# A change to a kernel

A Trainium2 kernel in raw Bass. Each change is traced through the code before it is run; then its result is given, and at the end why.

## The inputs

From the reference program:

~~~python
kernel_name = 'mk_decoder_preln_d4_seqx_r8_e7a077'
~~~

The reference program's inputs, by name, type and shape:

~~~text
x: float32 [8, 256, 128]
ctx_1024: float32 [8, 256, 128]
mask_Bx1xSxS2_ff0: float32 [8, 1, 256, 256]
L0_attn_w_attn: float32 [384, 128]
L0_attn_b_attn: float32 [384]
L0_attn_la_attn: float32 [32, 128]
L0_attn_lb_attn: float32 [384, 32]
L0_attn_w_proj: float32 [128, 128]
L0_attn_b_proj: float32 [128]
L0_attn_la_proj: float32 [32, 128]
L0_attn_lb_proj: float32 [128, 32]
L0_xattn_Wq: float32 [128, 128]
L0_xattn_bq: float32 [128]
L0_xattn_Wk: float32 [128, 128]
L0_xattn_bk: float32 [128]
L0_xattn_Wv: float32 [128, 128]
L0_xattn_bv: float32 [128]
L0_xattn_Wo: float32 [128, 128]
L0_xattn_bo: float32 [128]
L0_ffn_w_gate: int32 [384, 128]
L0_ffn_w_up: int32 [384, 128]
L0_ffn_w_down: int32 [128, 384]
L1_attn_Wq: float32 [128, 128]
L1_attn_Wk: float32 [128, 128]
L1_attn_Wv: float32 [128, 128]
L1_attn_Wo: float32 [128, 128]
L1_xattn_Wgq: float32 [64, 128]
L1_xattn_bgq: float32 [64]
L1_xattn_Wgk: float32 [64, 128]
L1_xattn_bgk: float32 [64]
L1_xattn_w_gate: float32 []
L1_xattn_b_gate: float32 []
L1_xattn_Wh: float32 [128, 128]
L1_xattn_bh: float32 [128]
L1_ffn_gate_w: float32 [8, 128]
L1_ffn_w1: float32 [8, 128, 512]
L1_ffn_w2: float32 [8, 512, 128]
L2_attn_Wq: float32 [128, 128]
L2_attn_Wk: float32 [128, 128]
L2_attn_Wv: float32 [128, 128]
L2_attn_Wo: float32 [128, 128]
L2_xattn_Wq: float32 [128, 128]
L2_xattn_Wk: float32 [128, 128]
L2_xattn_Wv: float32 [128, 128]
L2_ffn_gate_w: float32 [16, 128]
L2_ffn_w1: float32 [16, 128, 256]
L2_ffn_w2: float32 [16, 256, 128]
L3_xattn_wo_w: float32 [128, 128]
L3_xattn_wo_b: float32 [128]
L3_ffn_router_w: float32 [8, 128]
L3_ffn_expert_gate: float32 [8, 128, 256]
L3_ffn_expert_up: float32 [8, 128, 256]
L3_ffn_expert_down: float32 [8, 256, 128]
L3_ffn_shared_gate: float32 [128, 256]
L3_ffn_shared_up: float32 [128, 256]
L3_ffn_shared_down: float32 [256, 128]
~~~

## The kernel

This version passes the check below. Parts that the changes do not touch are left out, as marked.

~~~python
from contextlib import ExitStack
from dataclasses import dataclass
import numpy as np
import concourse.bass as bass
from concourse import mybir
F32 = mybir.dt.float32
BF16 = mybir.dt.bfloat16
I32 = mybir.dt.int32
U32 = mybir.dt.uint32
ALU = mybir.AluOpType
ACT = mybir.ActivationFunctionType
AX = mybir.AxisListType
P = 128
B, S, D = 8, 256, 128
TPB = S // P
NT = B * TPB
# ... lines 17 to 28 left out
        self.sem, self.n = sem, n
# ... lines 30 to 40 left out
    def step(self, ins):
        ins.then_inc(self.count.sem, 1)
        self.k += 1
        self.eng.wait_ge(self.count.sem, self.count.now(self.b, self.k))
# ... lines 45 to 64 left out
        self.ctxT = sb("ctx_T", [P, NT * P])
# ... lines 66 to 72 left out
        self.identb = sb("identb", [P, P], BF16)
        self.ones_row = sb("ones_row", [1, S])
        self.bias = sb("bias_rows", [1, 4, P])
# ... lines 76 to 88 left out
def load_and_turn(nc, mem, w, dram):
    with ExitStack() as ctx:
# ... lines 91 to 93 left out
        def sem(name):
            return sems(name)
# ... lines 96 to 114 left out
        built, turned, moved_act, moved_dve = sem("ident_built"), sem("turned"), sem("moved_by_act"), sem("moved_by_dve")
# ... lines 116 to 284 left out
                    nc.vector.tensor_scalar(w["rows4"][:, j:j + 1], kind[:, 0, 0:1], 8.0 * j, None, ALU.is_equal)
# ... lines 286 to 364 left out
def quad_heads(nc, mem, w, name, layers, *, scale, wq_rot=None, wk_rot=None, loads=(), clear=()):
    GROUPS, ITEMS, SLOT, RING = 3, 12, 32, 8
    MOST = -LEAST
    rope = wq_rot is not None
    biased = layers[0].bo is not None
    NB = B * len(layers)
    LAST = ITEMS * NB
# ... lines 372 to 375 left out
    with ExitStack() as ctx:
# ... lines 377 to 381 left out
        def sem(n):
            return sems(f"{name}_{n}")
        h, hT = sb("h", [P, TPB, D]), sb("hT", [P, 2, S])
        qT, kT, km = sb("qT", [P, 3, S]), sb("kT", [P, 3, S]), sb("km", [P, 3, 4, S])
        turned = sb("roped", [P, 4, S]) if rope else None
# ... lines 387 to 389 left out
        raw, yT = sb("raw", [P, 2, S]), sb("yT", [P, 2, S])
        wo_rows = sb("wo_rows", [P, len(layers), 2, P])
        out_bias = sb("out_bias", [P, len(layers), D]) if biased else None
        psS, psE = [ps(f"psS{r}") for r in range(4)], [ps(f"psE{i}") for i in range(2)]
        psO, psM = ps("psO"), ps("psM")
        O = psO[:].rearrange("p (a q) -> p a q", a=2)
        scales, consts, centred, s_bn, s_rstd = sem("scales"), sem("consts"), sem("centred"), sem("stats_done"), sem("scale_ready")
        s_rows, s_rows_kept, s_biased = sem("out_rows"), sem("out_rows_kept"), sem("x_biased")
        s_h, s_turn, s_hT = sem("h_ready"), sem("h_turned"), sem("hT_ready")
        s_q, s_qT, s_k, s_kT, s_km = sem("q_projected"), sem("qT_ready"), sem("k_projected"), sem("kT_ready"), sem("k_masked")
# ... lines 400 to 402 left out
        s_raw, s_den, s_ln, s_rec = sem("raw_ready"), sem("sums_spread"), sem("log_ready"), sem("reciprocal_ready")
        s_yT, s_out, s_x = sem("yT_ready"), sem("out_done"), sem("x_done")
        s_rq, s_rk = sem("q_roped"), sem("k_roped")
        chain = sem("dve_chain")
        def place(i):
# ... lines 408 to 423 left out
        with nc.Block() as block:
            if loads:
                @block.sync
                def _(sp):
                    for dst, src in loads:
                        sp.dma_start(dst, src).then_inc(w["late"], 16)
                    for dst, src in clear:
                        sp.dma_start(dst, src).then_inc(w["zeroed"], 16)
            @block.gpsimd
            def _(pool):
                def next_h(b):
# ... lines 435 to 442 left out
                    rstd = mem.rstd[:, x_tiles(b)].unsqueeze(2).to_broadcast([P, TPB, D])
# ... lines 444 to 446 left out
                def combine(b):
                    pool.wait_ge(s_rq, b + 1)
                    if b >= 3:
                        pool.wait_ge(s_score, ITEMS * (b - 2))
                    nc.gpsimd.tensor_tensor(qT[:, b % 3, :], turned[:, 0, :], turned[:, 1, :], ALU.add).then_inc(s_qT, 1)
                    pool.wait_ge(s_rk, b + 1)
                    if b >= 3:
                        pool.wait_ge(s_km, b - 2)
# ... lines 455 to 460 stand in the diff
                        last = nc.gpsimd.tensor_scalar(km[:, b % 3, j, :], kT[:, b % 3, :], w["rows4"][:, j:j + 1], None, ALU.mult)
                    last.then_inc(s_km, 1)
                def add_bias(b):
                    pool.wait_ge(s_rows_kept, len(layers))
                    pool.wait_ge(s_h, b + 1)
                    at = mem.x[:, x_tiles(b), :]
                    nc.gpsimd.tensor_tensor(at, at, out_bias[:, b // B, :].unsqueeze(1).to_broadcast([P, TPB, D]), ALU.add).then_inc(s_biased, 1)
                def divide(b):
# ... lines 469 to 512 stand in the diff
                        pe.wait_ge(s_v, b)
                    for t in range(TPB):
                        last = nc.tensor.transpose(psM[:, t * P:(t + 1) * P], h[:, t, :], mem.ident[:])
                    last.then_inc(s_turn, 1)
                def source(b):
                    return mem.ctxT[:, b % B * S:(b % B + 1) * S] if of(b).cross else hT[:, b % 2, :]
                def queries(b):
                    pe.wait_ge(s_hT, b + 1)
                    nc.tensor.matmul(psM[:, 0:S], of(b).wq, hT[:, b % 2, :], start=True, stop=True)
                    if rope:
                        nc.tensor.matmul(psM[:, S:2 * S], wq_rot, hT[:, b % 2, :], start=True, stop=True).then_inc(s_q, 1)
                    else:
                        nc.tensor.matmul(psM[:, S:2 * S], of(b).wk, source(b), start=True, stop=True).then_inc(s_q, 1)
                def keys(b):
                    pe.wait_ge(s_rq, b + 1)
                    nc.tensor.matmul(psM[:, 0:S], of(b).wk, hT[:, b % 2, :], start=True, stop=True)
                    nc.tensor.matmul(psM[:, S:2 * S], wk_rot, hT[:, b % 2, :], start=True, stop=True).then_inc(s_k, 1)
                def values(b):
                    if rope:
                        pe.wait_ge(s_rk, b + 1)
                    else:
                        pe.wait_ge(s_qT, b + 1)
                        pe.wait_ge(s_kT, b + 1)
# ... lines 536 to 539 left out
                def score(group):
# ... lines 541 to 543 left out
                    if g == 0:
                        pe.wait_ge(s_km, b + 1)
# ... lines 546 to 552 left out
                def turn_exp(i):
# ... lines 554 to 556 left out
                    else:
                        pe.wait_ge(s_rows_kept, len(layers))
# ... lines 559 to 561 left out
                def weigh(b, r):
# ... lines 563 to 565 left out
                    if r == 0 and b >= 1:
                        pe.wait_ge(s_x, b)
# ... lines 568 to 578 left out
                def spread_sums(b):
                    pe.wait_ge(s_raw, b + 1)
                    nc.tensor.matmul(psO[:], w["spread"][:], raw[:], start=True, stop=True).then_inc(s_den, 1)
                def project(b):
                    pe.wait_ge(s_yT, b + 1)
                    for t in range(TPB):
                        for a in range(2):
# ... lines 586 to 610 stand in the diff
                            weigh(b - 1, 0)
                        if n == 1 and b > 0:
                            weigh(b - 1, 1)
                        if n == 2 and b > 0:
                            weigh(b - 1, 2)
# ... lines 616 to 622 stand in the diff
                        if n == (8 if rope else 7) and b + 2 < NB:
                            values(b + 2)
                        if n == 10 and b > 0:
                            project(b - 1)
                        if n == 11 and b + 3 < NB:
                            turn(b + 3)
# ... lines 629 to 635 stand in the diff
                act.preload_act_table_set("natural_log_exp_and_others")
# ... lines 637 to 647 stand in the diff
                    act.wait_ge(scales, 3 + b)
                    nc.scalar.activation(mem.rstd[:, x_tiles(b)], mem.lnv[:, x_tiles(b)], ACT.Exp, scale=-0.5).then_inc(s_rstd, 1)
                def keep_qk(b):
                    act.wait_ge(s_q, b + 1)
                    if b >= 3:
                        act.wait_ge(s_score, ITEMS * (b - 2))
                        act.wait_ge(s_km, b - 2)
                    for dst, at, bias, done in ((kT, psM[:, S:2 * S], of(b).bk, s_kT), (qT, psM[:, 0:S], of(b).bq, s_qT)):
                        if bias is None:
                            nc.scalar.copy(dst[:, b % 3, :], at).then_inc(done, 1)
                        else:
                            nc.scalar.activation(dst[:, b % 3, :], at, ACT.Identity, bias=w["bias_cols"][:, bias:bias + 1]).then_inc(done, 1)
                def exponent(i):
                    act.wait_ge(s_red, i + 1)
                    n = 512 // pieces(i)
                    for j in range(pieces(i)):
                        at = e[:, i % RING, j * n:(j + 1) * n]
                        last = nc.scalar.activation(at, at, ACT.Exp, bias=neg[:, i % RING, j:j + 1], scale=-1.0)
                    last.then_inc(s_exp, 1)
                def keep(i):
                    b, _, r = place(i)
                    act.wait_ge(s_et, i + 1)
                    if b >= 1:
                        act.wait_ge(s_pv, 4 * (b - 1) + r + 1)
                    nc.scalar.copy(kept_at(i), turned_exp(i)).then_inc(s_kept_act, 1)
                def invert(b):
                    act.wait_ge(s_den, b + 1)
                    if b >= 1:
                        act.wait_ge(s_out, b)
# ... lines 677 to 702 stand in the diff
                        dve.wait_ge(s_vp, b - 1)
                    nc.vector.tensor_copy(hT[:, b % 2, :], psM[:, 0:S]).then_inc(s_hT, 1)
                def rotate(b):
                    dve.wait_ge(s_q, b + 1)
                    if b >= 1:
                        dve.wait_ge(s_qT, b)
                    nc.vector.tensor_tensor(turned[:, 0:2, :], psM[:].rearrange("p (a s) -> p a s", a=2), w["rope"][:],
                                            ALU.mult).then_inc(s_rq, 1)
                def rotate_keys(b):
                    dve.wait_ge(s_k, b + 1)
                    if b >= 1:
# ... lines 714 to 720 stand in the diff
                    nc.vector.tensor_copy(v[:, b % 3, :].rearrange("p (g e) -> p g e", e=SLOT)[:, :, 0:HD],
                                          psM[:, 0:S].rearrange("p (g e) -> p g e", e=HD)).then_inc(s_v, 1)
                def reduce(i):
                    b, g, r = place(i)
# ... lines 725 to 729 left out
                    for j in range(pieces(i)):
                        at = slice(j * n, (j + 1) * n)
                        last = nc.vector.tensor_tensor_reduce(out=e[:, i % RING, at], in0=psS[r][:, at], in1=hidden, scale=-scale, scalar=MOST,
                                                              op0=ALU.add, op1=ALU.min, accum_out=neg[:, i % RING, j:j + 1])
                    last.then_inc(s_red, 1)
                def keep(i):
                    b, _, r = place(i)
                    dve.wait_ge(s_et, i + 1)
                    if b >= 1:
                        dve.wait_ge(s_pv, 4 * (b - 1) + r + 1)
                    nc.vector.tensor_copy(kept_at(i), turned_exp(i)).then_inc(s_kept_dve, 1)
                def keep_raw(b):
                    dve.wait_ge(s_pv, 4 * (b + 1))
                    if b >= 1:
                        dve.wait_ge(s_yT, b)
                    nc.vector.tensor_copy(raw[:], O).then_inc(s_raw, 1)
                def settle_x(b):
                    if biased:
                        dve.wait_ge(s_biased, b + 1)
# ... lines 749 to 754 stand in the diff
                    steps.step(last)
                    for t in range(TPB):
# ... lines 757 to 778 stand in the diff
                    if n == 10 and b + 2 < NB and rope:
# ... lines 780 to 790 stand in the diff
    MOST = -LEAST
    with ExitStack() as ctx:
# ... lines 793 to 797 left out
        def sem(n):
            return sems(f"{name}_{n}")
        h, qT, km = sb("h", [P, TPB, D]), sb("qT", [P, 3, S]), sb("km", [P, 2, 4, S])
# ... lines 801 to 804 left out
        raw, yT = sb("raw", [P, 2, S]), sb("yT", [P, 2, S])
        wo_rows, out_bias, proj = sb("wo_rows", [P, 2, P]), sb("out_bias", [P, D]), sb("proj", [P, TPB, D])
        psS, psE = [ps(f"psS{r}") for r in range(4)], [ps(f"psE{i}") for i in range(2)]
        psO, psM = ps("psO"), ps("psM")
        O = psO[:].rearrange("p (a q) -> p a q", a=2)
        scales, consts, centred = sem("scales"), sem("consts"), sem("centred")
        s_rows, s_rows_kept = sem("out_rows"), sem("out_rows_kept")
        s_mask = [sem("even_mask_loaded"), sem("odd_mask_loaded")]
        s_h, s_turn, s_hT, s_km, s_v = sem("h_ready"), sem("h_turned"), sem("hT_ready"), sem("k_masked"), sem("v_ready")
# ... lines 814 to 820 stand in the diff
                eng.wait_ge(s_kept_dve, i // 2 + 1)
            else:
                eng.wait_ge(s_kept_act, i // 2 + 1)
        def place(i):
# ... lines 825 to 828 left out
        def kept_at(i):
            b, r, t, pair = place(i)
            return probs[:, r, 2 * pair:2 * pair + 2, :, t * P:(t + 1) * P]
        def turned(i):
            return psE[i % 2][:].rearrange("p (j u q) -> p j u q", j=2, u=2)
        with nc.Block() as block:
# ... lines 835 to 841 left out
            def _(pool):
                def next_h(b):
# ... lines 844 to 853 left out
                def keep_v(b):
                    if b >= 2:
                        pool.wait_ge(s_pv, 4 * (b - 1))
                    pool.wait_ge(consts, 3)
                    nc.gpsimd.tensor_copy(v[:, b % 2, :].rearrange("p (g e) -> p g e", e=SLOT)[:, :, 0:HD],
                                          mem.ctx[:, b * TPB:(b + 1) * TPB, :].rearrange("p t (h e) -> p (t h) e", e=HD)).then_inc(s_v, 1)
                def keys(b):
                    if b >= 2:
                        pool.wait_ge(s_score, ITEMS * (b - 1))
                    for j in range(4):
                        last = nc.gpsimd.tensor_scalar(km[:, b % 2, j, :], mem.ctxT[:, b * S:(b + 1) * S], w["rows4"][:, j:j + 1], None, ALU.mult)
                    last.then_inc(s_km, 1)
# ... lines 866 to 875 stand in the diff
                    at = v[:, i, :].rearrange("p (g e) -> p g e", e=SLOT)
                    nc.gpsimd.memset(at[:, :, HD:VW], 1.0).then_inc(consts, 1)
                keep_v(0)
                keep_v(1)
                next_h(2)
                for b in range(B):
                    if b + 3 < B:
                        next_h(b + 3)
                    if 2 <= b + 1 < B:
                        keep_v(b + 1)
                    if b > 0:
# ... lines 887 to 895 stand in the diff
                        last = nc.tensor.matmul(psO[:, (a + 1) * P:(a + 2) * P], w["place"][:, a, :], wo, start=True, stop=True)
                    last.then_inc(s_rows, 1)
                def turn(b):
                    pe.wait_ge(s_h, b + 1)
                    if b >= 1:
                        pe.wait_ge(s_hT, b)
                    for t in range(TPB):
                        last = nc.tensor.transpose(psM[:, t * P:(t + 1) * P], h[:, t, :], mem.ident[:])
                    last.then_inc(s_turn, 1)
                def score(group):
# ... lines 906 to 908 left out
                    if group % GROUPS == 0:
                        pe.wait_ge(s_km, b + 1)
                        pe.wait_ge(s_hT, b + 1)
                    for r in range(4):
                        _, _, t, pair = place(4 * group + r)
                        rows = slice(32 * r, 32 * r + 32)
                        nc.tensor.matmul(psS[r][:], qT[rows, b % 3, t * P:(t + 1) * P], km[rows, b % 2, 2 * pair:2 * pair + 2, :],
                                         start=True, stop=True).then_inc(s_score, 1)
                def turn_exp(i):
# ... lines 918 to 920 left out
                    for c in range(4):
                        last = nc.tensor.transpose(psE[i % 2][:, c * P:(c + 1) * P], e[:, i % RING, c * P:(c + 1) * P], mem.ident[:])
                    last.then_inc(s_et, 1)
                def weigh(b, r):
                    half, odd = divmod(r, 2)
                    wait_kept(pe, ITEMS * b + ITEMS - 4 + r)
# ... lines 927 to 933 stand in the diff
                        for j in range(4):
                            at = (u * H + 4 * r + j) * SLOT - 16 * odd
# ... lines 936 to 938 left out
                def spread_sums(b):
                    pe.wait_ge(s_raw, b + 1)
                    nc.tensor.matmul(psO[:], w["spread"][:], raw[:], start=True, stop=True).then_inc(s_den, 1)
                def project(b):
                    pe.wait_ge(s_yT, b + 1)
                    for t in range(TPB):
                        for a in range(2):
                            last = nc.tensor.matmul(psO[:, t * P:(t + 1) * P], yT[:, a, t * P:(t + 1) * P], wo_rows[:, a, :],
# ... lines 947 to 952 stand in the diff
                for b in range(B):
                    for n in range(ITEMS):
                        i = ITEMS * b + n
                        g, r = divmod(n, 4)
                        if r == 1 and i + 3 < LAST:
                            score(i // 4 + 1)
# ... lines 959 to 967 left out
                        if n == 8 and b + 2 < B:
                            turn(b + 2)
                        if n == 12 and b > 0:
                            project(b - 1)
# ... lines 972 to 978 stand in the diff
                act.preload_act_table_set("natural_log_exp_and_others")
                nc.scalar.activation(mem.lnv[:], mem.mv[:, :, 1], ACT.Ln, bias=mem.eps[:]).then_inc(scales, 1)
                act.wait_ge(scales, 1)
                nc.scalar.activation(mem.rstd[:], mem.lnv[:], ACT.Exp, scale=-0.5).then_inc(scales, 1)
                act.wait_ge(s_rows, 1)
                nc.scalar.copy(out_bias[:], psO[:, 0:D])
                nc.scalar.copy(wo_rows[:], psO[:, P:3 * P].rearrange("p (a n) -> p a n", a=2)).then_inc(s_rows_kept, 1)
                def keep_h(b):
                    act.wait_ge(s_turn, b + 1)
                    if b >= 3:
                        act.wait_ge(s_score, ITEMS * (b - 2))
                    nc.scalar.copy(qT[:, b % 3, :], psM[:, 0:S]).then_inc(s_hT, 1)
# ... lines 991 to 996 left out
                def keep(i):
                    b, r, _, _ = place(i)
                    act.wait_ge(s_et, i + 1)
                    if b >= 1:
                        act.wait_ge(s_pv, 4 * (b - 1) + r + 1)
                    nc.scalar.copy(kept_at(i), turned(i)).then_inc(s_kept_act, 1)
                def keep_raw(b):
                    act.wait_ge(s_pv, 4 * (b + 1))
                    if b >= 1:
                        act.wait_ge(s_yT, b)
                    nc.scalar.copy(raw[:], O).then_inc(s_raw, 1)
                def invert(b):
                    act.wait_ge(s_den, b + 1)
                    if b >= 1:
                        act.wait_ge(s_out, b)
# ... lines 1012 to 1031 left out
            def _(dve):
                steps = Chain(dve, Count(chain, 0))
                def reduce(i):
# ... lines 1035 to 1039 left out
                    for j in range(2):
                        last = nc.vector.tensor_tensor_reduce(out=e[:, i % RING, j * S:(j + 1) * S], in0=psS[r][:, j * S:(j + 1) * S],
# ... lines 1042 to 1044 left out
                def keep(i):
                    b, r, _, _ = place(i)
                    dve.wait_ge(s_et, i + 1)
                    if b >= 1:
                        dve.wait_ge(s_pv, 4 * (b - 1) + r + 1)
                    nc.vector.tensor_copy(kept_at(i), turned(i)).then_inc(s_kept_dve, 1)
# ... lines 1051 to 1059 stand in the diff
                        last = nc.vector.bn_stats(mem.stats[:, t, :], mem.x[:, b * TPB + t, :])
                    steps.step(last)
# ... lines 1062 to 1078 stand in the diff
    LAST = STEPS * B
    with ExitStack() as ctx:
# ... lines 1081 to 1085 left out
        def sem(n):
            return sems(f"{name}_{n}")
        h = sb("h", [P, TPB, D])
        hT = sb("hT", [P, 2, S])
        qT, kT = sb("qT", [P, 3, S]), sb("kT", [P, 3, S])
# ... lines 1091 to 1094 left out
        raw, late, rest, yT = sb("raw", [P, 2, S]), sb("raw_late", [P, 2, P]), sb("rest", [P, 2, S]), sb("yT", [P, 2, S])
        left = sb("left", [P, 2, P])
        wo_rows, wv_nat, wv_rows = sb("wo_rows", [P, 2, P]), sb("wv_nat", [P, P]), sb("wv_rows", [P, 2, P])
        psL = [ps(f"psL{i}") for i in range(6)]
        psO, psM = ps("psO"), ps("psM")
        scales, consts = sem("scales"), sem("consts")
        s_rows, s_rows_kept, s_vrows, s_vrows_kept = sem("out_rows"), sem("out_rows_kept"), sem("v_rows"), sem("v_rows_kept")
        s_h, s_turn, s_hT = sem("h_ready"), sem("h_turned"), sem("hT_ready")
        s_q, s_qT, s_kT, s_qm = sem("qk_projected"), sem("qT_ready"), sem("kT_ready"), sem("q_masked")
# ... lines 1104 to 1106 left out
        s_raw, s_den, s_late, s_rest, s_left = (sem("raw_ready"), sem("sums_spread"), sem("late_sums_spread"), sem("rest_ready"),
                                                sem("left_ready"))
        s_yT, s_out, s_x = sem("yT_ready"), sem("out_done"), sem("x_done")
        shares = sem("early_share")
        chain = sem("dve_chain")
        def place(s):
# ... lines 1113 to 1116 left out
        def bank(s, a):
            return psL[2 * (s % 3) + a]
        with nc.Block() as block:
            @block.gpsimd
            def _(pool):
# ... lines 1122 to 1126 left out
                def variants(b):
                    pool.wait_ge(s_qT, b + 1)
                    if b >= 3:
                        pool.wait_ge(s_z, 2 * STEPS * (b - 2))
                    for j in range(4):
                        last = nc.gpsimd.tensor_scalar(qm[:, b % 3, j, :], qT[:, b % 3, :], w["rows4"][:, j:j + 1], None, ALU.mult)
                    last.then_inc(s_qm, 1)
# ... lines 1134 to 1152 left out
            def _(pe):
                def warm(n):
                    for _ in range(n):
                        nc.tensor.matmul(psL[5][:], mem.identb[:], mem.identb[:].unsqueeze(1).to_broadcast([P, 4, P]), start=True, stop=True)
                def out_rows():
                    nc.tensor.transpose(psL[5][:, 0:P], wv, mem.ident[:])
                    for a in range(2):
                        last = nc.tensor.matmul(psL[5][:, (a + 1) * P:(a + 2) * P], w["place"][:, a, :], wo, start=True, stop=True)
                    last.then_inc(s_rows, 1)
                def value_rows():
                    pe.wait_ge(s_rows_kept, 1)
                    nc.tensor.matmul(psL[4][:, 0:S], wv_nat[:], w["place"][:], start=True, stop=True).then_inc(s_vrows, 1)
                def turn(b):
# ... lines 1166 to 1173 left out
                def queries(b):
                    pe.wait_ge(s_hT, b + 1)
                    nc.tensor.matmul(psM[:, 0:S], wq, hT[:, b % 2, :], start=True, stop=True)
                    nc.tensor.matmul(psM[:, S:2 * S], wk, hT[:, b % 2, :], start=True, stop=True).then_inc(s_q, 1)
                def values(b):
                    pe.wait_ge(s_qT, b + 1)
                    pe.wait_ge(s_kT, b + 1)
                    for t in range(TPB):
                        last = nc.tensor.matmul(psM[:, t * P:(t + 1) * P], hT[:, b % 2, t * P:(t + 1) * P], wv, start=True, stop=True)
                    last.then_inc(s_vp, 1)
# ... lines 1184 to 1315 left out
            def _(act):
# ... lines 1317 to 1320 left out
                def keep_h(b):
                    act.wait_ge(s_turn, b + 1)
                    if b >= 2:
                        act.wait_ge(s_vt, b - 1)
                    nc.scalar.copy(hT[:, b % 2, :], psM[:, 0:S]).then_inc(s_hT, 1)
                def keep_qk(b):
                    act.wait_ge(s_q, b + 1)
                    if b >= 3:
                        act.wait_ge(s_z, 2 * STEPS * (b - 2))
                        act.wait_ge(s_qm, b - 2)
                    nc.scalar.mul(qT[:, b % 3, :], psM[:, 0:S], scale).then_inc(s_qT, 1)
                    nc.scalar.copy(kT[:, b % 3, :], psM[:, S:2 * S]).then_inc(s_kT, 1)
# ... lines 1333 to 1383 left out
            def _(dve):
# ... lines 1385 to 1387 left out
                def next_h(b):
# ... lines 1389 to 1395 left out
                def keep_v(b):
                    dve.wait_ge(s_vp, b + 1)
                    if b >= 3:
                        dve.wait_ge(s_pv, 4 * (b - 2))
                    nc.vector.tensor_copy(v[:, b % 3, :].rearrange("p (g e) -> p g e", e=SLOT)[:, :, 0:HD],
                                          psM[:, 0:S].rearrange("p (g e) -> p g e", e=HD)).then_inc(s_v, 1)
# ... lines 1402 to 1470 left out
        def sem(n):
            return sems(f"{name}_{n}")
        h, hT = sb("h", [P, HB, TPB, D]), sb("hT", [P, TB, S])
        if causal:
            qT, kT, v = sb("qT", [P, 2, S]), sb("kT", [P, 2, S]), sb("v", [P, 3, TPB, D])
# ... lines 1476 to 1480 left out
        psT, psQ, psV, psE = ps("psT"), ps("psQ"), ps("psV"), ps("psE")
        psS, psG = [ps("psS0"), ps("psS1")], ps("psG") if gnosis else None
        psO = [ps("psO")] if gnosis else [ps("psO0"), ps("psO1")]
# ... lines 1484 to 1488 left out
        s_et, s_eT, s_pv, s_rec = sem("e_turned"), sem("eT_ready"), sem("pv_done"), sem("reciprocal_ready")
        s_quarter = sem("quarter_ready")
        s_y, s_yt, s_yT, s_out, s_x = sem("y_ready"), sem("y_turned"), sem("yT_ready"), sem("out_done"), sem("x_done")
        s_bn, s_bias, s_bias_kept, s_biased = sem("stats_chain"), sem("bias_spread"), sem("bias_kept"), sem("x_biased")
        def queries(b):
            return qT[:, b % 2, :] if causal else hT[:, b % TB, :]
        def keys(b):
            return kT[:, b % 2, :] if causal else hT[:, b % TB, :] if dilated else mem.ctxT[:, b * S:(b + 1) * S]
        def values(b, k):
            return v[:, b % 3, k, :] if causal else h[:, b % HB, k, :] if dilated else mem.ctx[:, b * TPB + k, :]
# ... lines 1499 to 1509 left out
                def turn(b):
                    pe.wait_ge(s_h, b + 1)
                    if b >= 1:
                        pe.wait_ge(s_hT, b)
                    for t in range(TPB):
                        last = nc.tensor.transpose(psT[:, t * P:(t + 1) * P], h[:, b % HB, t, :], mem.ident[:])
                    last.then_inc(s_turn, 1)
# ... lines 1517 to 1710 left out
                def keep_v(b):
                    dve.wait_ge(s_proj, b + 1)
                    if b >= 3:
                        dve.wait_ge(s_pv, b - 2)
                    nc.vector.tensor_copy(v[:, b % 3, :, :], psV[:, 0:S].rearrange("p (t d) -> p t d", t=TPB)).then_inc(s_v, 1)
# ... lines 1716 to 1742 left out
                def divide(b):
                    dve.wait_ge(s_pv, b + 1)
                    if b >= 2:
                        dve.wait_ge(s_yt, b - 1)
                    nc.vector.tensor_tensor(y[:, b % 2, :, :], psO[0][:, 0:S].rearrange("p (t d) -> p t d", t=TPB),
                                            rec[:, b % 2, :].unsqueeze(2).to_broadcast([P, TPB, D]), ALU.mult).then_inc(s_y, 1)
# ... lines 1749 to 1806 left out
        def sem(n):
            return sems(f"{name}_{n}")
# ... lines 1809 to 1813 left out
        s_up, s_act, s_hid, s_down, s_x, s_bn = (sem(n) for n in ("up_done", "act_done", "hidden_ready", "down_done", "x_done", "stats_done"))
# ... lines 1815 to 1866 left out
                def keep_h(c):
                    act.wait_ge(s_turned, c + 1)
                    nc.scalar.copy(hT[:, c * WIDE:(c + 1) * WIDE], psT[c % 2][:]).then_inc(s_hT, 1)
# ... lines 1870 to 1919 left out
def turn_and_route(nc, mem, w, name, gate, n, logits, hT=None, h_all=None):
# ... lines 1921 to 1928 left out
        def sem(name_):
            return sems(f"{name}_{name_}")
# ... lines 1931 to 1962 left out
                def turn(c):
                    pe.wait_ge(s_h, c + 1)
                    for t in range(CHUNK):
                        last = nc.tensor.transpose(psT[c][:, t * P:(t + 1) * P], h_all[:, c * CHUNK + t, :], mem.ident[:])
                    last.then_inc(s_turned, 1)
# ... lines 1968 to 1980 left out
        def sem(n):
            return sems(f"{name}_{n}")
# ... lines 1983 to 1990 left out
        chain, e_done, turned, back_turned = sem("chain"), sem("exp_done"), sem("rows_turned"), sem("marks_turned")
# ... lines 1992 to 2049 left out
        def sem(n):
            return sems(f"{name}_{n}")
# ... lines 2052 to 2058 left out
        s_wide, s_gate, s_put, s_out, s_x, s_bn = sem("widened"), sem("gates_wide"), sem("put_ready"), sem("out_done"), sem("x_done"), sem("stats_done")
# ... lines 2060 to 2201 left out
        def sem(n):
            return sems(f"{name}_{n}")
# ... lines 2204 to 2208 left out
        total, rank, at, fits = sb("total", [P, CHUNK]), sb("rank", [P, 2, CHUNK]), sb("at", [P, 2, CHUNK]), sb("fits", [P, 2, CHUNK])
# ... lines 2210 to 2338 left out
        def sem(n):
            return sems(f"{name}_{n}")
# ... lines 2341 to 2349 left out
        s_x, s_bn, s_side = sem("x_done"), sem("stats_done"), sem("side_kept")
# ... lines 2351 to 2498 left out
        def sem(n):
            return sems(f"{name}_{n}")
        wide = [P, NT, E]
        top, key, equal, one = sb("top", [P, NT, 1]), sb("key", [P, NT, 1]), sb("equal", wide), sb("onehot", wide)
        score, rank = sb("score", [P, NT]), sb("rank", [P, NT, 1])
        before = [sb(f"ahead{i}", [P, 8 + NT, E]) for i in range(2)]
# ... lines 2505 to 2520 left out
        s_turned, s_xT, s_back, s_x, s_out = (sem(n) for n in ("rows_turned", "rowsT_ready", "rows_back", "x_done", "stored"))
# ... lines 2522 to 2760 left out
def decoder(nc, dram, out):
    with ExitStack() as ctx:
        def sb(name, shape, dt=F32):
            return ctx.enter_context(nc.sbuf_tensor(name, shape, dt))
        mem = Mem(nc, ctx)
# ... lines 2766 to 2773 left out
        w["rope"] = sb("rope_cos_sin", [P, 2, S])
# ... lines 2775 to 2790 left out
        w["rows4"], w["low4"], w["sel4"] = sb("quad_rows", [P, 4]), sb("low_rows", [P, 1]), sb("quad_sel", [P, 4, P], BF16)
        w["bias_cols"] = sb("bias_columns", [P, 6])
        w["place"], w["spread"] = sb("place_rows", [P, 2, P]), sb("spread_sums", [P, P])
# ... lines 2794 to 2804 left out
        w["late"] = ctx.enter_context(nc.semaphore("experts_loaded"))
# ... lines 2806 to 2816 left out
        keep = int(2.0 * S / 8)
        with nc.sbuf_tensor("h1", [P, NT, D], F32) as h_all, nc.sbuf_tensor("logits1", [P, NT, 8], F32) as logits, \
                nc.sbuf_tensor("place1", [P, TPB, B * 8], F32) as place, nc.sbuf_tensor("place_rows1", [B * 8, S], BF16) as place_rows, \
                nc.sbuf_tensor("gate_rows1", [B * 8, S], F32) as gate_rows:
# ... lines 2821 to 2829 left out
        with nc.sbuf_tensor("h2", [P, 2, NT, ROW2], F32) as rows:
# ... lines 2831 to 2834 left out
        with nc.sbuf_tensor("hT3", [P, NT * P], F32) as hT, nc.sbuf_tensor("h3", [P, NT, ROW3], F32) as rows, \
                nc.sbuf_tensor("logits3", [P, NT, 8], F32) as logits:
# ... lines 2837 to 2869 left out
~~~

## The check

Each version is built for the chip and then run in the instruction-level simulator with its race detector on. The run must end, and the outputs must be finite and agree with the reference within bounds. A version can fail by a data race, a semaphore race, a deadlock, NaN or inf, wrong values, a read of memory that it has not written, or a refusal by the build. The simulator fills memory that was never written with NaN and refuses most reads of bytes that still belong to an earlier tile. The race detector takes semaphore waits and drains, with what follows from them, as order. Queue order serves between TensorE's matmuls and transposes, except in the row-tile case below; on another engine it does not order a compute instruction's write after an earlier compute instruction's read, whatever the distance. It also counts as data races, when nothing orders them, two engines on one PSUM bank and 32-partition quadrant, reads included; two matmuls from different row tiles of one tiling mode into one bank and quadrant; and two Pool instructions in which different Q7 cores both read or both write the same 16 partitions, the cores being counted from each operand's start partition. A wait on an engine's compute instruction covers its earlier compute instructions. Most reads of SBUF or PSUM bytes last written under another tensor's name are refused, padding included.

## Change 1, to the kernel above

~~~diff
--- before.py
+++ after.py
@@ -455,6 +455,8 @@
                     nc.gpsimd.tensor_tensor(kT[:, b % 3, :], turned[:, 2, :], turned[:, 3, :], ALU.add).then_inc(s_kT, 1)
                 def variants(b):
                     pool.wait_ge(s_kT, b + 1)
+                    if b == 1:
+                        pool.wait_ge(s_km, 1)
                     if b >= 3:
                         pool.wait_ge(s_score, ITEMS * (b - 2))
                     for j in range(4):
@@ -469,44 +471,44 @@
                     pool.wait_ge(s_rec, b + 1)
                     nc.gpsimd.tensor_tensor(yT[:], yT[:], raw[:], ALU.mult).then_inc(s_yT, 1)
                 next_h(0)
-                next_h(1)
                 nc.gpsimd.memset(v[:], 0.0).then_inc(consts, 1)
                 pool.wait_ge(consts, 1)
                 for i in range(3):
                     at = v[:, i, :].rearrange("p (g e) -> p g e", e=SLOT)
                     nc.gpsimd.memset(at[:, :, HD:VW], 1.0).then_inc(consts, 1)
-                for b in range(2):
-                    if rope:
-                        combine(b)
-                    variants(b)
-                    next_h(b + 2)
+                next_h(1)
+                next_h(2)
+                if rope:
+                    combine(1)
+                variants(1)
+                next_h(3)
                 for b in range(NB):
+                    if b + 2 < NB and rope:
+                        combine(b + 2)
+                    if b > 0 and rope:
+                        divide(b - 1)
                     if b + 2 < NB:
-                        if rope:
-                            combine(b + 2)
                         variants(b + 2)
                     if biased:
                         add_bias(b)
-                    if b > 0:
+                    if b > 0 and not rope:
                         divide(b - 1)
                     if b + 4 < NB:
                         next_h(b + 4)
-                divide(NB - 1)
             @block.tensor
             def _(pe):
                 def warm(n):
                     for _ in range(n):
                         nc.tensor.matmul(psS[3][:], mem.identb[:], mem.identb[:].unsqueeze(1).to_broadcast([P, 4, P]), start=True, stop=True)
-                def out_rows():
-                    for n, layer in enumerate(layers):
-                        bank = psE[n]
-                        if biased:
-                            nc.tensor.matmul(bank[:, 0:D], mem.ones_row[0:1, 0:P], mem.bias[0:1, layer.bo, :], start=True, stop=False)
-                            nc.tensor.matmul(bank[:, 0:D], w["bias_cols"][:, layer.bv:layer.bv + 1].to_broadcast([P, P]), layer.wo,
-                                             start=False, stop=True)
-                        for a in range(2):
-                            last = nc.tensor.matmul(bank[:, (a + 1) * P:(a + 2) * P], w["place"][:, a, :], layer.wo, start=True, stop=True)
-                        last.then_inc(s_rows, 1)
+                def out_rows(n):
+                    layer, bank = layers[n], psE[n]
+                    if biased:
+                        nc.tensor.matmul(bank[:, 0:D], mem.ones_row[0:1, 0:P], mem.bias[0:1, layer.bo, :], start=True, stop=False)
+                        nc.tensor.matmul(bank[:, 0:D], w["bias_cols"][:, layer.bv:layer.bv + 1].to_broadcast([P, P]), layer.wo,
+                                         start=False, stop=True)
+                    for a in range(2):
+                        last = nc.tensor.matmul(bank[:, (a + 1) * P:(a + 2) * P], w["place"][:, a, :], layer.wo, start=True, stop=True)
+                    last.then_inc(s_rows, 1)
                 def turn(b):
                     pe.wait_ge(s_h, b + 1)
                     if b >= 1:
@@ -586,25 +588,31 @@
                             last = nc.tensor.matmul(psO[:, t * P:(t + 1) * P], yT[:, a, t * P:(t + 1) * P], wo_rows[:, b // B, a, :],
                                                     start=a == 0, stop=a == 1)
                     last.then_inc(s_out, 1)
-                out_rows()
-                warm(20)
-                for b in range(2):
-                    turn(b)
-                    warm(3)
-                    queries(b)
-                    warm(5)
-                    if rope:
-                        keys(b)
-                        warm(4)
-                    if b == 1:
-                        warm(6)
-                        score(0)
-                    values(b)
-                turn(2)
+                out_rows(0)
+                warm(2)
+                turn(0)
+                warm(1)
+                queries(0)
+                if rope:
+                    keys(0)
+                if len(layers) > 1:
+                    out_rows(1)
+                values(0)
+                warm(2)
+                score(0)
                 for b in range(NB):
                     for n in range(ITEMS):
                         i = ITEMS * b + n
                         g, r = divmod(n, 4)
+                        if b == 0 and n == 0:
+                            turn(1)
+                        if b == 0 and n == 1:
+                            queries(1)
+                        if b == 0 and n == 2 and rope:
+                            keys(1)
+                        if b == 0 and n == 3:
+                            values(1)
+                            turn(2)
                         if r == 1 and i + 3 < LAST:
                             score(i // 4 + 1)
                         if n == 0 and b > 0:
@@ -616,7 +624,7 @@
                             weigh(b - 1, 3)
                         if n == 4 and b + 2 < NB:
                             queries(b + 2)
-                        if n == 6 and b > 0:
+                        if n == 5 and b > 0:
                             spread_sums(b - 1)
                         if n == 6 and b + 2 < NB and rope:
                             keys(b + 2)
@@ -629,7 +637,9 @@
                         turn_exp(i)
                 for r in range(4):
                     weigh(NB - 1, r)
+                warm(2)
                 spread_sums(NB - 1)
+                warm(5)
                 project(NB - 1)
             @block.scalar
             def _(act):
@@ -637,11 +647,11 @@
                 nc.scalar.activation(mem.lnv[:], mem.mv[:, :, 1], ACT.Ln, bias=mem.eps[:]).then_inc(scales, 1)
                 act.wait_ge(scales, 1)
                 nc.scalar.activation(mem.rstd[:], mem.lnv[:], ACT.Exp, scale=-0.5).then_inc(scales, 1)
-                for n, bank in enumerate(psE[0:len(layers)]):
+                def keep_rows(n):
                     act.wait_ge(s_rows, n + 1)
                     if biased:
-                        nc.scalar.copy(out_bias[:, n, :], bank[:, 0:D])
-                    nc.scalar.copy(wo_rows[:, n, :, :], bank[:, P:3 * P].rearrange("p (a n) -> p a n", a=2)).then_inc(s_rows_kept, 1)
+                        nc.scalar.copy(out_bias[:, n, :], psE[n][:, 0:D])
+                    nc.scalar.copy(wo_rows[:, n, :, :], psE[n][:, P:3 * P].rearrange("p (a n) -> p a n", a=2)).then_inc(s_rows_kept, 1)
                 def scale_rows(b):
                     act.wait_ge(s_bn, b + 1)
                     nc.scalar.activation(mem.lnv[:, x_tiles(b)], mem.mv[:, x_tiles(b), 1], ACT.Ln, bias=mem.eps[:]).then_inc(scales, 1)
@@ -677,26 +687,29 @@
                     nc.scalar.activation(yT[:], O, ACT.Ln).then_inc(s_ln, 1)
                     act.wait_ge(s_ln, b + 1)
                     nc.scalar.activation(yT[:], yT[:], ACT.Exp, scale=-1.0).then_inc(s_rec, 1)
+                keep_rows(0)
                 if not rope:
                     keep_qk(0)
-                    keep_qk(1)
+                if len(layers) > 1:
+                    keep_rows(1)
                 for i in range(LAST):
                     b, n = divmod(i, ITEMS)
                     exponent(i)
                     if i >= 2 and i % 2 == 0:
                         keep(i - 2)
+                    if i == 2 and not rope:
+                        keep_qk(1)
                     if n == 5 and 2 <= b and b - 2 + B < NB:
                         scale_rows(b - 2)
                     if n == 5 and b + 2 < NB and not rope:
                         keep_qk(b + 2)
-                    if n == 8 and b > 0:
+                    if n == 7 and b > 0:
                         invert(b - 1)
                 keep(LAST - 2)
                 invert(NB - 1)
             @block.vector
             def _(dve):
                 steps = Chain(dve, Count(chain, 0))
-                dve.wait_ge(consts, 4)
                 def keep_h(b):
                     dve.wait_ge(s_turn, b + 1)
                     if b >= 2:
@@ -714,7 +727,15 @@
                         dve.wait_ge(s_kT, b)
                     nc.vector.tensor_tensor(turned[:, 2:4, :], psM[:].rearrange("p (a s) -> p a s", a=2), w["rope"][:],
                                             ALU.mult).then_inc(s_rk, 1)
+                def combine(dst, at, done):
+                    nc.vector.tensor_tensor(dst[:, 0, :], turned[:, at, :], turned[:, at + 1, :], ALU.add).then_inc(done, 1)
+                def variants():
+                    dve.wait_ge(s_kT, 1)
+                    for j in range(4):
+                        last = nc.vector.tensor_scalar(km[:, 0, j, :], kT[:, 0, :], w["rows4"][:, j:j + 1], None, ALU.mult)
+                    last.then_inc(s_km, 1)
                 def keep_v(b):
+                    dve.wait_ge(consts, 4)
                     dve.wait_ge(s_vp, b + 1)
                     if b >= 3:
                         dve.wait_ge(s_pv, 4 * (b - 2))
@@ -749,6 +770,7 @@
                     dve.wait_ge(s_out, b + 1)
                     xb = mem.x[:, x_tiles(b), :]
                     nc.vector.tensor_tensor(xb, xb, psO[:, 0:S].rearrange("p (t d) -> p t d", t=TPB), ALU.add).then_inc(s_x, 1)
+                def measure_x(b):
                     dve.wait_ge(s_x, b + 1)
                     for t in range(TPB):
                         last = nc.vector.bn_stats(mem.stats[:, t, :], mem.x[:, b % B * TPB + t, :])
@@ -757,22 +779,36 @@
                         last = nc.vector.bn_aggr(mem.mv[:, b % B * TPB + t, :], mem.stats[:, t, :])
                     steps.step(last)
                     dve.sem_inc(s_bn, 1)
-                for b in range(2):
-                    keep_h(b)
-                    if rope:
-                        rotate(b)
-                        rotate_keys(b)
-                    keep_v(b)
+                keep_h(0)
+                if rope:
+                    rotate(0)
+                    dve.wait_ge(s_rq, 1)
+                    combine(qT, 0, s_qT)
+                    rotate_keys(0)
+                    dve.wait_ge(s_rk, 1)
+                    combine(kT, 2, s_kT)
+                variants()
+                keep_v(0)
                 for i in range(LAST):
                     b, n = divmod(i, ITEMS)
                     reduce(i)
+                    if i == 0:
+                        keep_h(1)
+                    if i == 1 and rope:
+                        rotate(1)
+                    if i == 2 and rope:
+                        rotate_keys(1)
+                    if i == 3:
+                        keep_v(1)
                     if i % 2 == 1 and i >= 4:
                         keep(i - 4)
+                    if n == 2 and b >= 2:
+                        settle_x(b - 2)
                     if n == 3 and b >= 2:
-                        settle_x(b - 2)
+                        measure_x(b - 2)
                     if n == 4 and b + 2 < NB:
                         keep_h(b + 2)
-                    if n == 7 and b > 0:
+                    if n == 6 and b > 0:
                         keep_raw(b - 1)
                     if n == 8 and b + 2 < NB and rope:
                         rotate(b + 2)
@@ -780,11 +816,16 @@
                         rotate_keys(b + 2)
                     if n == 11 and b + 2 < NB:
                         keep_v(b + 2)
+                keep(LAST - 3)
                 settle_x(NB - 2)
-                keep(LAST - 3)
                 keep(LAST - 1)
+                measure_x(NB - 2)
                 keep_raw(NB - 1)
+                dve.wait_ge(s_raw, NB)
+                dve.wait_ge(s_rec, NB)
+                nc.vector.tensor_tensor(yT[:], yT[:], raw[:], ALU.mult).then_inc(s_yT, 1)
                 settle_x(NB - 1)
+                measure_x(NB - 1)
 def masked_heads(nc, mem, w, name, *, wo, bo, dram_mask, probs_at):
     GROUPS, ITEMS, SLOT, RING = 4, 16, 32, 8
     LAST = ITEMS * B
@@ -814,7 +855,7 @@
         s_score, s_red, s_exp, s_et = sem("scores_filled"), sem("scores_reduced"), sem("exp_ready"), sem("exp_turned")
         s_kept_act, s_kept_dve, s_pv = sem("probs_kept_by_act"), sem("probs_kept_by_dve"), sem("pv_done")
         s_raw, s_den, s_ln, s_rec = sem("raw_ready"), sem("sums_spread"), sem("log_ready"), sem("reciprocal_ready")
-        s_yT, s_out, s_x = sem("yT_ready"), sem("out_done"), sem("x_done")
+        s_yT, s_out, s_taken, s_x = sem("yT_ready"), sem("out_done"), sem("projection_taken"), sem("x_done")
         chain = sem("dve_chain")
         def wait_kept(eng, i):
             if i % 2 == 1:
@@ -866,10 +907,10 @@
                 def divide(b):
                     pool.wait_ge(s_rec, b + 1)
                     nc.gpsimd.tensor_tensor(yT[:], yT[:], raw[:], ALU.mult).then_inc(s_yT, 1)
-                keys(0)
                 next_h(0)
                 next_h(1)
                 nc.gpsimd.memset(v[:], 0.0).then_inc(consts, 1)
+                pool.wait_ge(s_km, 1)
                 keys(1)
                 pool.wait_ge(consts, 1)
                 for i in range(2):
@@ -887,9 +928,11 @@
                         divide(b - 1)
                     if b + 2 < B:
                         keys(b + 2)
-                divide(B - 1)
             @block.tensor
             def _(pe):
+                def warm(n):
+                    for _ in range(n):
+                        nc.tensor.matmul(psS[3][:], mem.identb[:], mem.identb[:].unsqueeze(1).to_broadcast([P, 4, P]), start=True, stop=True)
                 def out_rows():
                     nc.tensor.matmul(psO[:, 0:D], mem.ones_row[0:1, 0:P], mem.bias[0:1, bo, :], start=True, stop=True)
                     for a in range(2):
@@ -927,7 +970,7 @@
                     pe.wait_ge(s_v, b + 1)
                     if r == 0:
                         if b >= 1:
-                            pe.wait_ge(s_x, b)
+                            pe.wait_ge(s_taken, b)
                         else:
                             pe.wait_ge(s_rows_kept, 1)
                     for u in range(TPB):
@@ -947,6 +990,7 @@
                                                     start=a == 0, stop=a == 1)
                     last.then_inc(s_out, 1)
                 out_rows()
+                warm(6)
                 turn(0)
                 score(0)
                 turn(1)
@@ -972,7 +1016,9 @@
                         turn_exp(i)
                 for r in range(4):
                     weigh(B - 1, r)
+                warm(2)
                 spread_sums(B - 1)
+                warm(5)
                 project(B - 1)
             @block.scalar
             def _(act):
@@ -1051,9 +1097,13 @@
                 def settle_x(b):
                     dve.wait_ge(s_out, b + 1)
                     dve.wait_ge(s_rows_kept, 1)
+                    if b >= 1:
+                        dve.wait_ge(s_x, b)
+                    nc.vector.tensor_tensor(proj[:], psO[:, 0:S].rearrange("p (t d) -> p t d", t=TPB),
+                                            out_bias[:].unsqueeze(1).to_broadcast([P, TPB, D]), ALU.add).then_inc(s_taken, 1)
+                def measure_x(b):
                     xb = mem.x[:, b * TPB:(b + 1) * TPB, :]
-                    steps.step(nc.vector.tensor_tensor(proj[:], psO[:, 0:S].rearrange("p (t d) -> p t d", t=TPB),
-                                                       out_bias[:].unsqueeze(1).to_broadcast([P, TPB, D]), ALU.add))
+                    dve.wait_ge(s_taken, b + 1)
                     nc.vector.scalar_tensor_tensor(xb, proj[:], 0.0, xb, ALU.max, ALU.add).then_inc(s_x, 1)
                     dve.wait_ge(s_x, b + 1)
                     for t in range(TPB):
@@ -1062,17 +1112,27 @@
                     for t in range(TPB):
                         last = nc.vector.bn_aggr(mem.mv[:, b * TPB + t, :], mem.stats[:, t, :])
                     steps.step(last)
+                for j in range(4):
+                    last = nc.vector.tensor_scalar(km[:, 0, j, :], mem.ctxT[:, 0:S], w["rows4"][:, j:j + 1], None, ALU.mult)
+                last.then_inc(s_km, 1)
                 for i in range(LAST):
                     b, n = divmod(i, ITEMS)
                     reduce(i)
                     if i % 2 == 1 and i >= 4:
                         keep(i - 4)
+                    if n == 1 and b >= 2:
+                        settle_x(b - 2)
                     if n == 3 and b >= 2:
-                        settle_x(b - 2)
+                        measure_x(b - 2)
+                keep(LAST - 3)
                 settle_x(B - 2)
-                keep(LAST - 3)
                 keep(LAST - 1)
+                measure_x(B - 2)
+                dve.wait_ge(s_raw, B)
+                dve.wait_ge(s_rec, B)
+                nc.vector.tensor_tensor(yT[:], yT[:], raw[:], ALU.mult).then_inc(s_yT, 1)
                 settle_x(B - 1)
+                measure_x(B - 1)
 def stick_heads(nc, mem, w, name, *, wq, wk, wv, wo, probs_at, scale):
     STEPS, SLOT = 6, 32
     HALF_STEPS = STEPS // 2
~~~

### Trace

1. Hunks in order.
 - Quad Pool: `variants` gains `s_km` ≥ 1 at b = 1. The prologue loses block 0, `combine` and `divide` swap places in the rope loop, and `divide(NB - 1)` goes.
 - Quad PE: `out_rows(n)` is split (psE[n], `s_rows`). Block 1's `turn`, `queries`, `keys` and `values` (psM) move into items 0 to 3 of block 0. `spread_sums` moves from n = 6 to n = 5, and the tail gains `warm` (psS[3]).
 - Quad ACT: `keep_rows(n)`; `keep_qk(1)` moves to i = 2; `invert` moves to n = 7.
 - Quad DVE: block 0's `combine` and `variants` (qT, kT, km; `s_qT`, `s_kT`, `s_km`); the `consts` wait moves into `keep_v`. Block 1's psM reads move to i = 0 to 3. `settle_x` is split from `measure_x`, `keep_raw` moves to n = 6, and the last yT product is done here.
 - Masked: new `s_taken`, km block 0 on DVE, `warm` on PE, the last yT product on DVE.

2. Block 0's new DVE producers. `combine(qT, 0, s_qT)` follows `dve.wait_ge(s_rq, 1)`, and the kT one follows `s_rk` ≥ 1, so both same-engine reads of `turned` are ordered. All operands are SBUF and start at partition 0. Could Pool's second `s_qT` increment meet a wait for the first? Pool's `combine(1)` waits for `s_rq` ≥ 2, and `rotate(1)` waits for `s_qT` ≥ 1 before producing that. The same holds for `s_kT` through `rotate_keys(1)`. For `s_km`, the added `pool.wait_ge(s_km, 1)` orders the increments. No semaphore race.

3. Reuse of slot 0. Pool's `combine(3)` writes qT slot 0 after `s_score` ≥ 12 and kT slot 0 after `s_km` ≥ 1, which is now DVE's increment and follows its kT reads. `variants(3)` writes km slot 0 after `s_score` ≥ 12. This closes.

4. `consts` moved into `keep_v`. It guards v, which Pool fills with a memset and three ones-columns, total 4. `keep_v(0)` waits for 4 before its first write to v. Pool reaches 4 before `next_h(1)`, so nothing in that wait depends on PE. Closed.

5. psE split. `out_rows(1)` writes psE[1] before any `turn_exp`, and `turn_exp` still has the branch `pe.wait_ge(s_rows_kept, len(layers))`. ACT runs `keep_rows(0)`, `keep_qk(0)` when not rope, then `keep_rows(1)`, matching PE's order. Closed.

6. Block 1 inside block 0, rope case, run by hand. PE after the prologue has issued `score(0)`, filling psS[0] to psS[3] with items 0 to 3.
 - PE n = 0: `turn(1)`, then `turn_exp(0)`.
 - PE n = 1: `queries(1)`, then, since r = 1, `score(i // 4 + 1)` = `score(1)`, then `turn_exp(1)`.
 - PE n = 2: `keys(1)`, which increments `s_k` to 2.
 - DVE i = 0: `reduce(0)`, `keep_h(1)`.
 - DVE i = 1: `reduce(1)`, `rotate(1)`, waiting for `s_q` ≥ 2; `queries(1)` stands ahead of `score(1)`, so this is met.
 - DVE i = 2: `reduce(2)`, `rotate_keys(1)`, which opens with `dve.wait_ge(s_k, b + 1)`, that is `s_k` ≥ 2.
 - DVE i = 3: `reduce(3)`, `keep_v(1)`.

7. Can `score(1)` finish before `keys(1)` is issued? There are four score banks, `psS{r}` for r in 0 to 3, and `reduce(i)` reads `psS[r]` whole, in pieces. A block is 12 items in 3 groups of 4, so `score(1)` refills all four banks with items 4 to 7. Its r = 3 matmul overwrites psS[3], still holding item 3, until `reduce(3)` has read it. Apart from the one on `s_km` at g = 0, the waits inside `score` are among the left-out lines. A passing version must order that PE write behind the DVE read, because PE and DVE together on one bank and quadrant is a collision; the Trainium skill's PSUM page says the hardware does not arbitrate it. So the last part of `score(1)` needs `s_red` ≥ 4.

8. Closing the chain. `score(1)` waits for `reduce(3)`. `reduce(3)` sits behind `rotate_keys(1)` on DVE's queue, which waits for `s_k` ≥ 2. That increment is on the second matmul of `keys(1)`, at PE n = 2, behind `score(1)` at n = 1. PE's wait stands ahead in its stream, so `keys(1)` is never issued. No other instruction increments `s_k`. This is a cycle on every schedule.

9. Is it an artefact also present in the steady state? There, `keys(b + 2)` is at PE n = 6 and `rotate_keys(b + 2)` at DVE n = 10. The score refill at PE n = 5 needs reduces 4 to 7, all before DVE n = 10, and the refill at n = 9 comes after `keys`. So later blocks have no cycle. The previous version did block 1's keys and rotation before the item loop. Only the new n = 2 placement crosses the refill at n = 1.

10. Is rope in use? `decoder` allocates `w["rope"]` as `rope_cos_sin`, and the function has `wq_rot` and `wk_rot`; the call itself is among the left-out lines, so an active rope layer is very likely. Without rope, DVE i = 1 and 2 carry only reduces, `score(1)` completes, and `keep_qk(1)` on ACT at i = 2 is fed by `queries(1)`. That path would not lock.

11. Remaining quad items. Pool's `divide(b - 1)` now sits behind `combine(b + 2)`, which needs `rotate_keys(b + 2)` at DVE n = 10; that needs keys from PE n = 6 and scores issued at n = 5, so `project` at n = 10 is eventually fed. `spread_sums` at n = 5 follows `score(2)`, which needs `reduce(7)`. DVE passes `keep_raw` at n = 6 on the way, and that needs only the `weigh` calls of n = 0 to 2. The tail product waits for `s_raw` and `s_rec` ≥ NB, and `invert(NB - 1)` waits for `s_out` ≥ NB - 1, so `s_yT` increments stay ordered. These close.

12. Masked. `settle_x` waits for `s_x` ≥ b before rewriting `proj`, `measure_x` waits for `s_taken` ≥ b + 1, and `weigh` waits for `s_taken`, raised by the psO reader itself. `keys(1)` waits for DVE's `s_km`. The tail `warm` follows `weigh(B - 1, 3)`, whose `wait_kept` on DVE's last keep covers the last reduce of psS[3]. Closed.

13. Forecast: the certain fault is the PE and DVE cycle in block 0 of the rope layer: `score(1)` → `reduce(3)` → `rotate_keys(1)` → `keys(1)` → `score(1)`. It should stop the run before any output. What remains uncertain is the left-out `score` waits and the left-out call; no race or wrong value was found ahead of it.

Verdict before the run: it deadlocks (chance of passing: 8 in 100).

### Result

The version deadlocked.

~~~text
DeadlockException: Deadlock detected!
simulate(): machine quiescent with 34 timeline(s) still parked — deadlock:
  core 0 I-10717: parked on SemWait { wait: SyncWait { sync_type: semaphore, id: 136, ant_name: Some("L2a_k_roped"), wait_mode: sem_ge_imm, wait_value: Some(2), wait_reg: None }, receive_overhead_ns: 35 }
  core 0 I-10867: parked on SemWait { wait: SyncWait { sync_type: semaphore, id: 122, ant_name: Some("L2a_scores_reduced"), wait_mode: sem_ge_imm, wait_value: Some(4), wait_reg: None }, receive_overhead_ns: 29 }
  core 0 I-12058: parked on SemWait { wait: SyncWait { sync_type: semaphore, id: 122, ant_name: Some("L2a_scores_reduced"), wait_mode: sem_ge_imm, wait_value: Some(4), wait_reg: None }, receive_overhead_ns: 8 }
[cut]
~~~

## Trying a fix

Steps 6 to 8 found this cycle. The message parks a wait for `L2a_k_roped` ≥ 2 and two for `L2a_scores_reduced` ≥ 4; the rest is cut. `rotate_keys(1)` must follow `reduce(3)` on DVE, which frees `score(1)` and keeps PE's new placement of `keys(1)`.

~~~diff
--- before.py
+++ after.py
@@ -797,5 +797,5 @@
                     if i == 1 and rope:
                         rotate(1)
-                    if i == 2 and rope:
+                    if i == 3 and rope:
                         rotate_keys(1)
                     if i == 3:
~~~

`reduce(3)` now needs only `score(0)`, so `score(1)` can finish and PE reaches `keys(1)`. `rotate_keys(1)` then feeds `values(1)`, and `keep_v(1)` follows it in the same DVE item. `turn_exp(2)` needs only ACT's `keep(0)`, so it does not block `values(1)`. No count or buffer changes. The risk is a race or second deadlock hidden by the first, likely in left-out waits or the reordered tail; the printed waits close. Chance of passing: 80 in 100.

The patched version passed the check.

The run confirms that the cycle is gone and that no second fault lay behind it in the simulator; the patched version was not run on a chip. The patch cures the fault and gives up only the rotation's place ahead of `reduce(3)`. "must follow `reduce(3)`" is too strong: `keys(1)` ahead of `score(1)` on PE is another place. "needs only `score(0)`" is false, since `rotate(1)` stands ahead; "needs only ACT's `keep(0)`" omits `exponent(2)`, whose result `turn_exp(2)` transposes; the waits of `score` other than the one on `s_km` and most of those of `turn_exp` are left out, so the try rested on lines that are not printed.

## Why change 1 failed

The rule comes from the code: PE and DVE each take their instructions in order, so a consumer may not stand ahead of the reduction that its own producer is queued behind. In the first kernel, block 1's keys and rotation preceded the item loop.

A chip would hang as well: no semaphore increment is left to come (not run).

The trace in hindsight. The cause was reached; steps 6 to 8 decided it. Step 11 counts within a block in "follows `score(2)`, which needs `reduce(7)`"; as calls these numbers are false: `spread_sums` at n = 5 needs b > 0, so its first trip is i = 17, behind `score(5)`, which needs `reduce(19)`. DVE reaches `keep_raw(0)` at i = 18, before `reduce(19)`, so the step's conclusion of no cycle stands. Step 11 is also false in saying that `keep_raw` needs only the `weigh` calls: for b ≥ 1, `keep_raw(b)` also waits for `s_yT` at b, which Pool's `divide(b - 1)` raises a block earlier, so no cycle follows from it either. Step 1 is false in "`combine` and `divide` swap places": `combine` stays first in Pool's rope loop, and `divide` moves ahead of `variants` and `add_bias`.

Step 7 rested on the left-out waits of `score`, and step 10 on the left-out call. The message bears both out: waits for `L2a_scores_reduced` at 4, one of them likely PE's, and a rope wait under `L2a`. Steps 11 and 12 found no second fault; the patched version's pass agrees.

To carry over. When prologue work moves into the item loops of several engines, write each engine's order for the first trips and check that no consumer stands ahead of the reduction which frees the bank its own producer is queued behind.
